# A change to a kernel

A Trainium2 kernel in Tile for eight cores. Each change is traced through the code before it is run; then its result is given, and at the end why.

## The inputs

From the reference program:

~~~python
kernel_name = 'mk_seq_postln_d1_jaxref_r4_f0510f'
~~~

The reference program's inputs, by name, type and shape, before any split over the cores:

~~~text
L0_attn_x: bfloat16 [16, 512, 256]
L0_attn_in_w: bfloat16 [1024, 256]
L0_attn_conv_w: bfloat16 [512, 1, 4]
L0_attn_conv_b: bfloat16 [512]
L0_attn_xproj_w: bfloat16 [48, 512]
L0_attn_dt_w: bfloat16 [512, 16]
L0_attn_dt_b: bfloat16 [512]
L0_attn_A_log: bfloat16 [512, 16]
L0_attn_D: bfloat16 [512]
L0_attn_out_w: bfloat16 [256, 512]
L0_ffn_w1_w: bfloat16 [1024, 256]
L0_ffn_w1_s: bfloat16 [1024]
L0_ffn_w2_w: bfloat16 [1024, 256]
L0_ffn_w2_s: bfloat16 [1024]
L0_ffn_h1_w: bfloat16 [1024, 1024]
L0_ffn_h1_s: bfloat16 [1024]
L0_ffn_h2_w: bfloat16 [1024, 1024]
L0_ffn_h2_s: bfloat16 [1024]
L0_ffn_w3_w: bfloat16 [256, 1024]
L0_ffn_w3_s: bfloat16 [256]
~~~

## The kernel

This version passes the check below. Lines that stand in the diff are not repeated here, as marked.

~~~python
import concourse.bass as bass
from concourse import mybir
ACT = mybir.ActivationFunctionType
ALU = mybir.AluOpType
BF = mybir.dt.bfloat16
F16 = mybir.dt.float16
F32 = mybir.dt.float32
# ... lines 8 to 20 stand in the diff
    nc = tc.nc
    x = ins["L0_attn_x"]
    xtok = x.rearrange("b t d -> (b t) d")
    pools = []
    def mk(name, bufs, space=None):
        p = tc.tile_pool(name=name, bufs=bufs) if space is None else tc.tile_pool(name=name, bufs=bufs, space=space)
# ... lines 27 to 38 stand in the diff
    ms.__enter__()
# ... lines 40 to 96 stand in the diff
    st8 = {}
    out_wT = cst.tile([128, 4, 256], BF, name="out_wT")
    w1T = cst.tile([128, 2, 1024], BF, name="w1T")
    w2T = cst.tile([128, 2, 1024], BF, name="w2T")
    h1T = cst.tile([128, 8, 1024], BF, name="h1T")
    h2T = cst.tile([128, 8, 1024], BF, name="h2T")
    w3T = cst.tile([128, 8, 256], BF, name="w3T")
    xn = cst.tile([128, 8, 256], BF, name="xn")
    s3 = cst.tile([128, 256], BF, name="s3")
    fv = {}
    def load_t(lst):
        for t, key, nk in lst:
# ... lines 109 to 133 stand in the diff
                    for k in range(2):
                        nc.tensor.matmul(p[:, jj, :], lhsT=in_wT[:, k, j * 128:(j + 1) * 128], rhs=xT[:, k, tok], start=k == 0, stop=k == 1)
                dst = xx[b][:, 2 * jp:2 * jp + 2, 3 + t0:3 + t0 + T]
                if first and jp == 0:
                    nc.vector.tensor_copy(out=dst, in_=p[:])
                else:
                    nc.scalar.activation(dst, p[:], ACT.Copy)
            return run
        def conv(jp):
            def run():
                p = ps.tile([128, 2, T], F32, name="p")
                for jj in range(2):
                    j = jp * 2 + jj
                    for k in range(4):
                        nc.tensor.matmul(p[:, jj, :], lhsT=cdiag[:, j, k, :], rhs=xx[b][:, j, t0 + k:t0 + k + T], start=k == 0, stop=k == 3)
                for jj in range(2):
                    j = jp * 2 + jj
                    nc.scalar.activation(u[:, j, :], p[:, jj, :], ACT.Silu, bias=conv_b[:, j:j + 1])
            return run
        def gate(jp):
            def run():
                p = ps.tile([128, 2, T], F32, name="p")
                for jj in range(2):
                    j = 4 + jp * 2 + jj
                    for k in range(2):
                        nc.tensor.matmul(p[:, jj, :], lhsT=in_wT[:, k, j * 128:(j + 1) * 128], rhs=xT[:, k, tok], start=k == 0, stop=k == 1)
# ... lines 160 to 179 stand in the diff
                    nc.tensor.matmul(p[:, jj, :], lhsT=dt_wT[:, j * 128:(j + 1) * 128], rhs=xd[0:16, :], start=True, stop=True)
# ... lines 181 to 280 stand in the diff
        for i, s_ in enumerate(srcs):
            st = wk.tile([128, 6], F32, name="st")
            nc.vector.bn_stats(out=st[:], in_=s_)
            nc.vector.bn_aggr(out=mv[:, i, :], in_=st[:])
        ve = wk.tile([128, k], F32, name="ve")
        nc.vector.tensor_scalar(ve[:], mv[:, :, 1], 1e-5, None, ALU.add)
        y0 = wk.tile([128, k], F32, name="y0")
        nc.vector.tensor_scalar(y0[:].bitcast(I32), ve[:].bitcast(I32), 1, None, ALU.logical_shift_right)
        nc.vector.tensor_scalar(y0[:].bitcast(I32), y0[:].bitcast(I32), -1, 0x5F3759DF, ALU.mult, ALU.add)
        tt = wk.tile([128, k], F32, name="tt")
        for _ in range(2):
            nc.vector.tensor_mul(tt[:], y0[:], y0[:])
            nc.vector.scalar_tensor_tensor(tt[:], tt[:], -0.5, ve[:], ALU.mult, ALU.mult)
            nc.vector.scalar_tensor_tensor(y0[:], tt[:], 1.5, y0[:], ALU.add, ALU.mult)
# ... lines 295 to 322 stand in the diff
                for pp, wT in ((p1, w1T), (p2, w2T)):
                    for mm in range(2):
                        m = mp * 2 + mm
                        for k in range(2):
                            nc.tensor.matmul(pp[:, mm, :], lhsT=wT[:, k, m * 128:(m + 1) * 128], rhs=x1T[:, k, :], start=k == 0, stop=k == 1)
                for mm in range(2):
                    m = mp * 2 + mm
                    nc.scalar.activation(sl[:, mm, :], p1[:, mm, :], ACT.Silu, scale=fv["w1"][:, m:m + 1])
                f[mp] = (p2, sl)
            return run
        def f0b(mp):
            def run():
# ... lines 335 to 422 stand in the diff
~~~

## The check

Each version is built for the chip and then run in the instruction-level simulator with its race detector on. The run must end, and the outputs must be finite and agree with the reference within bounds. A version can fail by a data race, a semaphore race, a deadlock, NaN or inf, wrong values, a read of memory that it has not written, or a refusal by the build. The simulator fills memory that was never written with NaN and refuses most reads of bytes that still belong to an earlier tile. Tile gives a tile its slot at its first write; tiles of one tag take their slots in the order in which the code first writes them, while other ready work may be reordered; a deadlock over slots is found when the kernel is built. The race detector takes semaphore waits and drains, with what follows from them, as order. Queue order serves between TensorE's matmuls and transposes, except in the row-tile case below; on another engine it does not order a compute instruction's write after an earlier compute instruction's read, whatever the distance. It also counts as data races, when nothing orders them, two engines on one PSUM bank and 32-partition quadrant, reads included; two matmuls from different row tiles of one tiling mode into one bank and quadrant; and two Pool instructions in which different Q7 cores both read or both write the same 16 partitions, the cores being counted from each operand's start partition. A wait on an engine's compute instruction covers its earlier compute instructions. Most reads of SBUF or PSUM bytes last written under another tensor's name are refused, padding included.

## Change 1, to the kernel above

~~~diff
--- before.py
+++ after.py
@@ -8,13 +8,12 @@
 F32R = mybir.dt.float32r
 I32 = mybir.dt.int32
 N = 16
-T = 256
-G = 4
-NA = 8
-CHUNKS = [(0, 0), (0, 256), (1, 0), (1, 256)]
-BMODE = ["pe", "dve", "pe", "dve"]
-PE_N = [n for n in range(N) if BMODE[n // G] == "pe"]
-DV_S = [s for s in range(N // G) if BMODE[s] != "pe"]
+E = 512
+NA = 16
+LAG = 3
+CHUNKS = [(0, 0, 256), (0, 256, 256), (1, 0, 256), (1, 256, 128), (1, 384, 128)]
+PE_N = [0, 1, 2, 3, 4, 5, 6, 7, 8, 9, 10, 11]
+DV_N = [n for n in range(N) if n not in PE_N]
 def input_shard_spec():
     return {"L0_attn_x": (("core_a", "core_b", "hbm"), None, None)}
 def kernel(tc, ins, outs):
@@ -27,12 +26,12 @@
         pools.append(p)
         return p.__enter__()
     cst = mk("cst", 1)
-    hb = mk("hb", 4)
+    hb = mk("hb", 6)
     wk = mk("wk", 2)
     w1p = mk("w1p", 1)
     dr = mk("dr", 2, bass.MemoryType.DRAM)
-    psb = mk("psb", 1, bass.MemoryType.PSUM)
-    psy = mk("psy", 2, bass.MemoryType.PSUM)
+    psb = mk("psb", 3, bass.MemoryType.PSUM)
+    psy = mk("psy", 1, bass.MemoryType.PSUM)
     ps = mk("ps", 4, bass.MemoryType.PSUM)
     ET = mybir.EngineType
     ms = tc.manual_schedule(engines={ET.Activation, ET.PE, ET.DVE, ET.Pool, ET.SP})
@@ -40,57 +39,49 @@
     xT = cst.tile([128, 2, 1024], BF, name="xT")
     in_wT = cst.tile([128, 2, 1024], BF, name="in_wT")
     for k in range(2):
-        nc.sync.dma_start_transpose(out=in_wT[:, k, :], in_=ins["L0_attn_in_w"][:, k * 128:(k + 1) * 128])
+        nc.sync.dma_start_transpose(out=in_wT[:, k, 0:512], in_=ins["L0_attn_in_w"][0:512, k * 128:(k + 1) * 128])
         nc.sync.dma_start_transpose(out=xT[:, k, :], in_=xtok[:, k * 128:(k + 1) * 128])
+    for k in range(2):
+        nc.sync.dma_start_transpose(out=in_wT[:, k, 512:1024], in_=ins["L0_attn_in_w"][512:1024, k * 128:(k + 1) * 128])
     cw_b = cst.tile([128, 4, 4], BF, name="cw_b")
     nc.gpsimd.dma_start(out=cw_b[:], in_=ins["L0_attn_conv_w"][:, :, :].rearrange("(o p) a k -> p o (a k)", p=128))
+    ones = cst.tile([128, 512], BF, name="ones")
+    nc.vector.memset(ones[:], 1.0)
+    ident = cst.tile([128, 128], BF, name="ident")
+    nc.gpsimd.affine_select(out=ident[:], in_=ones[:, 0:128], pattern=[[-1, 128]], compare_op=ALU.is_equal, fill=0.0, base=0, channel_multiplier=1)
     xpr = cst.tile([48, 512], BF, name="xpr")
     nc.gpsimd.dma_start(out=xpr[:], in_=ins["L0_attn_xproj_w"][:, :])
-    dtw = cst.tile([128, 4, 16], BF, name="dtw")
-    nc.gpsimd.dma_start(out=dtw[:], in_=ins["L0_attn_dt_w"][:, :].rearrange("(o p) r -> p o r", p=128))
-    ones = cst.tile([128, 128], BF, name="ones")
-    nc.gpsimd.memset(ones[:], 1.0)
-    ident = cst.tile([128, 128], BF, name="ident")
-    nc.gpsimd.affine_select(out=ident[:], in_=ones[:], pattern=[[-1, 128]], compare_op=ALU.is_equal, fill=0.0, base=0, channel_multiplier=1)
-    identr = cst.tile([128, 128], F32R, name="identr")
-    nc.vector.tensor_copy(out=identr[:], in_=ident[:])
-    def vec(name, key, nb):
+    def vecl(name, key, nb):
         t = cst.tile([128, nb], BF, name=name + "_b")
         nc.gpsimd.dma_start(out=t[:], in_=ins[key][:].rearrange("(o p) -> p o", p=128), allow_slow_non_contiguous=True)
         f = cst.tile([128, nb], F32, name=name)
-        nc.vector.tensor_copy(out=f[:], in_=t[:])
-        return f
-    conv_b = vec("conv_b", "L0_attn_conv_b", 4)
-    dt_b = vec("dt_b", "L0_attn_dt_b", 4)
+        def cp(eng=nc.vector):
+            eng.tensor_copy(out=f[:], in_=t[:])
+        return f, cp
+    conv_b, cp_cb = vecl("conv_b", "L0_attn_conv_b", 4)
+    dtw = cst.tile([128, 4, 16], BF, name="dtw")
+    nc.gpsimd.dma_start(out=dtw[:], in_=ins["L0_attn_dt_w"][:, :].rearrange("(o p) r -> p o r", p=128))
+    dt_b, cp_dt = vecl("dt_b", "L0_attn_dt_b", 4)
     al = cst.tile([128, 4, 16], BF, name="al")
     nc.gpsimd.dma_start(out=al[:], in_=ins["L0_attn_A_log"][:, :].rearrange("(o p) n -> p o n", p=128))
-    Dv = vec("Dv", "L0_attn_D", 4)
+    Dv, cp_D = vecl("Dv", "L0_attn_D", 4)
+    pw = ps.tile([128, 512], F32, name="p")
+    for _ in range(18):
+        nc.tensor.matmul(pw[:], lhsT=ones[:, 0:128], rhs=ones[:], start=True, stop=True)
     cw = cst.tile([128, 4, 4], F32, name="cw")
     nc.vector.tensor_copy(out=cw[:], in_=cw_b[:])
-    A = cst.tile([128, 4, 16], F32, name="A")
-    nc.scalar.activation(A[:], al[:], ACT.Exp)
-    nc.vector.tensor_scalar(A[:], A[:], -1.0, None, ALU.mult)
     cdiag = cst.tile([128, 4, 4, 128], BF, name="cdiag")
-    Ddiag = cst.tile([128, 4, 128], BF, name="Ddiag")
     for j in range(4):
         for k in range(4):
             nc.vector.tensor_scalar(cdiag[:, j, k, :], ident[:], cw[:, j, k:k + 1], None, ALU.mult)
-    for j in range(4):
-        nc.gpsimd.tensor_scalar(Ddiag[:, j, :], ident[:], Dv[:, j:j + 1], None, ALU.mult)
+    A = cst.tile([128, 4, 16], F32, name="A")
+    Ddiag = cst.tile([128, 4, 128], BF, name="Ddiag")
+    identr = cst.tile([128, 128], F32R, name="identr")
     xprojT = cst.tile([128, 4, 48], BF, name="xprojT")
     dt_wT = cst.tile([16, 512], BF, name="dt_wT")
-    pt = ps.tile([128, 4, 48], BF, name="p")
-    for k in range(4):
-        nc.tensor.transpose(pt[:, k, :], xpr[:, k * 128:(k + 1) * 128], ident[0:48, 0:48])
-    nc.vector.tensor_copy(out=xprojT[:], in_=pt[:])
-    pt = ps.tile([16, 512], BF, name="p")
-    for k in range(4):
-        nc.tensor.transpose(pt[:, k * 128:(k + 1) * 128], dtw[:, k, :], ident[:])
-    nc.vector.tensor_copy(out=dt_wT[:], in_=pt[:])
     abufs = []
     for i in range(NA):
-        t = cst.tile([128, G, T], BF, name=f"a{i}")
-        nc.gpsimd.memset(t[:, :, 0:1], 0.0)
+        t = cst.tile([128, E], BF, name=f"a{i}")
         abufs.append(t)
     hprev = cst.tile([128, 4, 16], F32, name="hprev")
     xx = {}
@@ -109,25 +100,29 @@
             for k in range(nk):
                 nc.sync.dma_start_transpose(out=t[:, k, :], in_=ins[f"L0_{key}_w"][:, k * 128:(k + 1) * 128])
     def pre(ci):
-        b, t0 = CHUNKS[ci]
+        b, t0, T = CHUNKS[ci]
         tok = slice(b * 512 + t0, b * 512 + t0 + T)
+        NB = T // 128
         d = st8[ci] = {}
         first = ci == 0
         u = d["u"] = wk.tile([128, 4, T], F16, name="u")
         g = d["g"] = wk.tile([128, 4, T], BF, name="g")
         dl = d["dl"] = wk.tile([128, 4, T], F16, name="dl")
         v = d["v"] = wk.tile([128, 4, T], BF, name="v")
-        vT = d["vT"] = wk.tile([128, 2, 512], BF, name="vT")
-        dB = d["dB"] = wk.tile([128, 2, len(PE_N), 128], F16, name="dB")
-        BT = wk.tile([128, 2, 16], F32, name="BT")
+        vT = d["vT"] = wk.tile([128, NB, 512], BF, name="vT")
+        dB = d["dB"] = wk.tile([128, NB, len(PE_N), 128], F16, name="dB")
+        BT = wk.tile([128, NB, 16], F32, name="BT")
         xd = wk.tile([48, T], F16, name="xd")
         eng = nc.vector if first else nc.gpsimd
+        f = {}
         def xxm():
             if t0 == 0:
                 xx[b] = w1p.tile([128, 4, 515], F16, name="xx")
                 eng.memset(xx[b][:, :, 0:3], 0.0)
         def proj(jp):
             def run():
+                if jp == 0:
+                    xxm()
                 p = ps.tile([128, 2, T], F32, name="p")
                 for jj in range(2):
                     j = jp * 2 + jj
@@ -160,20 +155,35 @@
                 nc.scalar.activation(g[:, 2 * jp:2 * jp + 2, :], p[:], ACT.Silu)
             return run
         def xdbl():
-            p = ps.tile([48, T], F32, name="p")
+            p = f["xd"] = ps.tile([48, T], F32, name="p")
             for j in range(4):
                 nc.tensor.matmul(p[:], lhsT=xprojT[:, j, :], rhs=u[:, j, :], start=j == 0, stop=j == 3)
-            nc.vector.tensor_copy(out=xd[:], in_=p[:])
+        def xdbl2():
+            nc.vector.tensor_copy(out=xd[:], in_=f["xd"][:])
             scr = dr.tile([48, T], F16, name="scr")
             nc.sync.dma_start(out=scr[:], in_=xd[:])
             Cb = d["Cb"] = wk.tile([128, N, T], F16, name="Cb")
-            Bb = d["Bb"] = wk.tile([128, len(DV_S), G, T], F16, name="Bb")
-            for s in range(N // G):
-                nc.sync.dma_start(out=Cb[:, s * G:(s + 1) * G, :], in_=scr[32 + s * G:32 + (s + 1) * G, :].unsqueeze(0).broadcast_to([128, G, T]))
-                if s in DV_S:
-                    nc.sync.dma_start(out=Bb[:, DV_S.index(s), :, :], in_=scr[16 + s * G:16 + (s + 1) * G, :].unsqueeze(0).broadcast_to([128, G, T]))
-        def delta():
-            for jp in range(2):
+            nc.sync.dma_start(out=Cb[:, 0:4, :], in_=scr[32:36, :].unsqueeze(0).broadcast_to([128, 4, T]))
+            nc.sync.dma_start(out=Cb[:, 4:8, :], in_=scr[36:40, :].unsqueeze(0).broadcast_to([128, 4, T]))
+            if DV_N:
+                Bb = d["Bb"] = wk.tile([128, len(DV_N), T], F16, name="Bb")
+                nc.sync.dma_start(out=Bb[:], in_=scr[16 + DV_N[0]:17 + DV_N[-1], :].unsqueeze(0).broadcast_to([128, len(DV_N), T]))
+            nc.sync.dma_start(out=Cb[:, 8:16, :], in_=scr[40:48, :].unsqueeze(0).broadcast_to([128, 8, T]))
+        def pbt():
+            pB = f["pB"] = ps.tile([128, NB, 16], F32, name="p")
+            for tb in range(NB):
+                for j in range(4):
+                    nc.tensor.matmul(pB[:, tb, :], lhsT=u[:, j, tb * 128:(tb + 1) * 128], rhs=xprojT[:, j, 16:32], start=j == 0, stop=j == 3)
+        def pbt2():
+            nc.vector.tensor_copy(out=BT[:], in_=f["pB"][:])
+        def diag(i0):
+            def run():
+                for tb in range(NB):
+                    n0 = PE_N[i0]
+                    eng.tensor_mul(dB[:, tb, i0:i0 + 4, :], ident[:].unsqueeze(1).broadcast_to([128, 4, 128]), BT[:, tb, n0:n0 + 4].unsqueeze(2).broadcast_to([128, 4, 128]))
+            return run
+        def delta(jp):
+            def run():
                 p = ps.tile([128, 2, T], F32, name="p")
                 for jj in range(2):
                     j = jp * 2 + jj
@@ -181,100 +191,113 @@
                 for jj in range(2):
                     j = jp * 2 + jj
                     nc.scalar.activation(dl[:, j, :], p[:, jj, :], ACT.Softplus, bias=dt_b[:, j:j + 1])
-            if not first:
-                eng.tensor_mul(v[:], dl[:], u[:])
-            pB = ps.tile([128, 2, 16], F32, name="p")
-            for tb in range(2):
-                for j in range(4):
-                    nc.tensor.matmul(pB[:, tb, :], lhsT=u[:, j, tb * 128:(tb + 1) * 128], rhs=xprojT[:, j, 16:32], start=j == 0, stop=j == 3)
-            nc.vector.tensor_copy(out=BT[:], in_=pB[:])
-        def diag():
-            for i0 in range(0, len(PE_N), G):
-                for tb in range(2):
-                    n0 = PE_N[i0]
-                    eng.tensor_mul(dB[:, tb, i0:i0 + G, :], ident[:].unsqueeze(1).broadcast_to([128, G, 128]), BT[:, tb, n0:n0 + G].unsqueeze(2).broadcast_to([128, G, 128]))
-        def vtr():
-            if first:
-                for jp in range(2):
-                    eng.tensor_mul(v[:, 2 * jp:2 * jp + 2, :], dl[:, 2 * jp:2 * jp + 2, :], u[:, 2 * jp:2 * jp + 2, :])
-            for tb in range(2):
-                p = ps.tile([128, 512], BF, name="p")
-                for j in range(4):
-                    nc.tensor.transpose(p[:, j * 128:(j + 1) * 128], v[:, j, tb * 128:(tb + 1) * 128], ident[:])
-                nc.vector.tensor_copy(out=vT[:, tb, :], in_=p[:])
+            return run
+        def vmul(jp):
+            def run():
+                eng.tensor_mul(v[:, 2 * jp:2 * jp + 2, :], dl[:, 2 * jp:2 * jp + 2, :], u[:, 2 * jp:2 * jp + 2, :])
+            return run
+        def vtr(jp):
+            def run():
+                p = f["v", jp] = ps.tile([128, NB, 256], BF, name="p")
+                for tb in range(NB):
+                    for jj in range(2):
+                        nc.tensor.transpose(p[:, tb, jj * 128:(jj + 1) * 128], v[:, 2 * jp + jj, tb * 128:(tb + 1) * 128], ident[:])
+            return run
+        def vtr2(jp):
+            def run():
+                nc.vector.tensor_copy(out=vT[:, :, jp * 256:(jp + 1) * 256], in_=f["v", jp][:])
+            return run
         def a0f():
             if t0 > 0:
                 a0 = wk.tile([128, 4, 16], F32, name="a0")
-                nc.vector.tensor_mul(a0[:], A[:], dl[:, :, 0:1].broadcast_to([128, 4, 16]))
+                nc.gpsimd.tensor_mul(a0[:], A[:], dl[:, :, 0:1].broadcast_to([128, 4, 16]))
                 nc.scalar.activation(a0[:], a0[:], ACT.Exp)
                 d["a0"] = a0
-        return [(3, xxm), (3, proj(0)), (3, proj(1)), (4, conv(0)), (5, conv(1)), (5, gate(0)), (6, gate(1)),
-                (7, xdbl), (7, delta), (8, diag), (8, vtr), (9, a0f)]
-    STEPS = [(ci, j, s) for ci in range(len(CHUNKS)) for j in range(4) for s in range(N // G)]
-    SPC = 4 * (N // G)
-    bbs, hs, yps, c0s = {}, {}, {}, {}
+        if first:
+            return locals()
+        c = T / 256
+        return dict(
+            a=[(530 * c, 0, proj(0), []), (530 * c, 0, proj(1), [])],
+            b=[(1100 * c, 0, conv(0), []), (1100 * c, 0, conv(1), []), (530 * c, 0, gate(0), []), (530 * c, 0, gate(1), [])],
+            c=[(530 * c, 1, xdbl, [(1, xdbl2)]), (300, 0, pbt, [(1, pbt2), (2, diag(0)), (3, diag(4)), (4, diag(8))][:2 + len(PE_N) // 4]),
+               (530 * c, 2, lambda: (delta(0)(), delta(1)()), [(1, vmul(0)), (1, vmul(1)), (2, a0f)])],
+            d=[(300 * c, 4, vtr(0), [(1, vtr2(0))]), (300 * c, 0, vtr(1), [(1, vtr2(1))])])
+    STEPS = [(ci, j, n0) for ci, (b, t0, T) in enumerate(CHUNKS) for j in range(4) for n0 in range(0, N, E // T)]
+    bbs, hs, c0s = {}, {}, {}
     nexp = [0]
+    lastT = {}
     def exps(i):
-        ci, j, s = STEPS[i]
+        ci, j, n0 = STEPS[i]
+        T = CHUNKS[ci][2]
         a = abufs[i % NA]
-        for q in range(G):
-            n = s * G + q
-            nc.scalar.activation(a[:, q, 1:], st8[ci]["dl"][:, j, 1:], ACT.Exp, scale=A[:, j, n:n + 1])
+        if lastT.get(i % NA) != T:
+            lastT[i % NA] = T
+            nc.gpsimd.memset(a[:].rearrange("p (g t) -> p g t", t=T)[:, :, 0:1], 0.0)
+        for q in range(E // T):
+            n = n0 + q
+            nc.scalar.activation(a[:, q * T + 1:(q + 1) * T], st8[ci]["dl"][:, j, 1:], ACT.Exp, scale=A[:, j, n:n + 1])
     def fill(limit):
         while nexp[0] < min(limit, len(STEPS)):
+            if "dl" not in st8.get(STEPS[nexp[0]][0], {}):
+                break
             exps(nexp[0])
             nexp[0] += 1
     def bpe(i):
-        if i >= len(STEPS):
+        if i >= len(STEPS) or i in bbs:
             return
-        ci, j, s = STEPS[i]
+        ci, j, n0 = STEPS[i]
+        T = CHUNKS[ci][2]
         d = st8[ci]
-        if BMODE[s] == "pe":
-            bb = bbs[i] = psb.tile([128, G, T], F32, name="pb")
-            for q in range(G):
-                for tb in range(2):
-                    nc.tensor.matmul(bb[:, q, tb * 128:(tb + 1) * 128], lhsT=d["vT"][:, tb, j * 128:(j + 1) * 128], rhs=d["dB"][:, tb, PE_N.index(s * G + q), :], start=True, stop=True)
+        if n0 in PE_N:
+            bb = bbs[i] = psb.tile([128, E // T, T], F32, name="pb")
+            for q in range(E // T):
+                for tb in range(T // 128):
+                    nc.tensor.matmul(bb[:, q, tb * 128:(tb + 1) * 128], lhsT=d["vT"][:, tb, j * 128:(j + 1) * 128], rhs=d["dB"][:, tb, PE_N.index(n0 + q), :], start=True, stop=True)
     def scan(i):
-        ci, j, s = STEPS[i]
+        ci, j, n0 = STEPS[i]
+        b, t0, T = CHUNKS[ci]
+        G = E // T
         d = st8[ci]
-        t0 = CHUNKS[ci][1]
-        n0 = s * G
         a = abufs[i % NA]
-        if s == 0 and t0 > 0:
+        if n0 == 0 and t0 > 0:
             c0s[j] = wk.tile([128, 16], F32, name="c0")
             nc.vector.tensor_mul(c0s[j][:], hprev[:, j, :], d["a0"][:, j, :])
-        if BMODE[s] == "pe":
+        if n0 in PE_N:
             bb = bbs[i]
         else:
             bb = hb.tile([128, G, T], BF, name="bb")
-            nc.vector.tensor_mul(bb[:], d["Bb"][:, DV_S.index(s), :, :], d["v"][:, j, :].unsqueeze(1).broadcast_to([128, G, T]))
+            i0 = DV_N.index(n0)
+            nc.vector.tensor_mul(bb[:], d["Bb"][:, i0:i0 + G, :], d["v"][:, j, :].unsqueeze(1).broadcast_to([128, G, T]))
         if t0 > 0:
             nc.vector.tensor_add(bb[:, :, 0], bb[:, :, 0], c0s[j][:, n0:n0 + G])
         h = hs[i] = hb.tile([128, G, T], F32R, name="h")
-        nc.vector.tensor_tensor_scan(h[:].rearrange("p a b -> p (a b)"), a[:].rearrange("p a b -> p (a b)"), bb[:].rearrange("p a b -> p (a b)"), 0.0, ALU.mult, ALU.add)
-        if t0 == 0:
+        nc.vector.tensor_tensor_scan(h[:].rearrange("p a b -> p (a b)"), a[:], bb[:].rearrange("p a b -> p (a b)"), 0.0, ALU.mult, ALU.add)
+        if t0 + T < 512:
             nc.gpsimd.tensor_copy(out=hprev[:, j, n0:n0 + G], in_=h[:, :, T - 1])
         nc.gpsimd.tensor_mul(h[:], h[:], d["Cb"][:, n0:n0 + G, :])
+    ypt = psy.tile([128, 2, 256], F32, name="yp")
     def nsum(i):
         if i < 0 or i >= len(STEPS):
             return
-        ci, j, s = STEPS[i]
+        ci, j, n0 = STEPS[i]
+        T = CHUNKS[ci][2]
         d = st8[ci]
-        if s == 0:
-            yps[j] = psy.tile([128, T], F32, name="yp")
-            nc.tensor.matmul(yps[j][:], lhsT=Ddiag[:, j, :], rhs=d["u"][:, j, :], start=True, stop=False)
-        for q in range(G):
-            nc.tensor.matmul(yps[j][:], lhsT=identr[:], rhs=hs[i][:, q, :], start=False, stop=s * G + q == N - 1)
+        yp = ypt[:, j % 2, 0:T]
+        if n0 == 0:
+            nc.tensor.matmul(yp, lhsT=Ddiag[:, j, :], rhs=d["u"][:, j, :], start=True, stop=False)
+        for q in range(E // T):
+            nc.tensor.matmul(yp, lhsT=identr[:], rhs=hs[i][:, q, :], start=False, stop=n0 + q == N - 1)
     def gatey(i):
         if i < 0 or i >= len(STEPS):
             return
-        ci, j, s = STEPS[i]
-        if s != N // G - 1:
+        ci, j, n0 = STEPS[i]
+        T = CHUNKS[ci][2]
+        if n0 + E // T != N:
             return
         d = st8[ci]
         if j == 0:
             d["yg"] = wk.tile([128, 4, T], BF, name="yg")
-        nc.vector.tensor_mul(d["yg"][:, j, :], yps[j][:], d["g"][:, j, :])
+        nc.vector.tensor_mul(d["yg"][:, j, :], ypt[:, j % 2, 0:T], d["g"][:, j, :])
     def layernorm(srcs, dsts):
         k = len(srcs)
         mv = wk.tile([128, k, 2], F32, name="mv")
@@ -295,28 +318,34 @@
         for i in range(k):
             nc.vector.tensor_scalar(dsts[i], srcs[i], mv[:, i, 0:1], y0[:, i:i + 1], ALU.subtract, ALU.mult)
     def post(ci):
-        b, t0 = CHUNKS[ci]
+        b, t0, T = CHUNKS[ci]
         q0 = (b * 512 + t0) // 128
+        NB = T // 128
+        c = T / 256
         d = st8[ci]
-        x1 = wk.tile([128, 2, 256], BF, name="x1")
+        x1 = wk.tile([128, NB, 256], BF, name="x1")
         x1T = wk.tile([128, 2, T], BF, name="x1T")
-        h0 = wk.tile([128, 8, T], BF, name="hh")
         f = {}
         def op1():
-            p = f["op"] = ps.tile([128, 2, 256], F32, name="p")
-            for q in range(2):
+            p = f["op"] = ps.tile([128, NB, 256], F32, name="p")
+            for q in range(NB):
                 nc.tensor.matmul(p[:, q, :], lhsT=ident[:], rhs=xn[:, q0 + q, :], start=True, stop=False)
                 for j in range(4):
                     nc.tensor.matmul(p[:, q, :], lhsT=d["yg"][:, j, q * 128:(q + 1) * 128], rhs=out_wT[:, j, :], start=False, stop=j == 3)
-            layernorm([p[:, q, :] for q in range(2)], [x1[:, q, :] for q in range(2)])
+        def ln1():
+            p = f["op"]
+            layernorm([p[:, q, :] for q in range(NB)], [x1[:, q, :] for q in range(NB)])
         def op2():
-            pt = ps.tile([128, 2, T], BF, name="p")
+            pt = f["op"] = ps.tile([128, 2, T], BF, name="p")
             for k in range(2):
-                for q in range(2):
+                for q in range(NB):
                     nc.tensor.transpose(pt[:, k, q * 128:(q + 1) * 128], x1[:, q, k * 128:(k + 1) * 128], ident[:])
-            nc.vector.tensor_copy(out=x1T[:], in_=pt[:])
+        def op3():
+            nc.vector.tensor_copy(out=x1T[:], in_=f["op"][:])
         def f0a(mp):
             def run():
+                if mp == 0:
+                    f["h"] = wk.tile([128, 8, T], BF, name="hh")
                 p1 = ps.tile([128, 2, T], F32, name="p")
                 p2 = ps.tile([128, 2, T], F32, name="p")
                 sl = wk.tile([128, 2, T], BF, name="sl")
@@ -335,88 +364,194 @@
                 p2, sl = f[mp]
                 for mm in range(2):
                     m = mp * 2 + mm
-                    nc.vector.scalar_tensor_tensor(h0[:, m, :], p2[:, mm, :], fv["w2"][:, m:m + 1], sl[:, mm, :], ALU.mult, ALU.mult)
-            return run
-        f["h"] = h0
-        def fha(wT, mp):
+                    nc.vector.scalar_tensor_tensor(f["h"][:, m, :], p2[:, mm, :], fv["w2"][:, m:m + 1], sl[:, mm, :], ALU.mult, ALU.mult)
+            return run
+        def fha(wT, m):
             def run():
                 src = f["h"]
-                p = f[mp] = ps.tile([128, 2, T], F32, name="p")
-                for mm in range(2):
-                    m = mp * 2 + mm
-                    for k in range(8):
-                        nc.tensor.matmul(p[:, mm, :], lhsT=wT[:, k, m * 128:(m + 1) * 128], rhs=src[:, k, :], start=k == 0, stop=k == 7)
+                if m % 2 == 0:
+                    f[m // 2] = ps.tile([128, 2, T], F32, name="p")
+                p = f[m // 2]
+                for k in range(8):
+                    nc.tensor.matmul(p[:, m % 2, :], lhsT=wT[:, k, m * 128:(m + 1) * 128], rhs=src[:, k, :], start=k == 0, stop=k == 7)
             return run
         def fhb(nm):
             def run():
                 dst = wk.tile([128, 8, T], BF, name="hh")
-                for mp in range(4):
-                    for mm in range(2):
-                        m = mp * 2 + mm
-                        nc.scalar.activation(dst[:, m, :], f[mp][:, mm, :], ACT.Gelu, scale=fv[nm][:, m:m + 1])
+                for m in range(8):
+                    nc.scalar.activation(dst[:, m, :], f[m // 2][:, m % 2, :], ACT.Gelu, scale=fv[nm][:, m:m + 1])
                 f["h"] = dst
             return run
-        mine = wk.tile([128, 2, 256], BF, name="mine")
+        mine = wk.tile([128, NB, 256], BF, name="mine")
         def fin1():
             src = f["h"]
-            p = f["op"] = ps.tile([128, 2, 256], F32, name="p")
-            for q in range(2):
+            p = f["op"] = ps.tile([128, NB, 256], F32, name="p")
+            for q in range(NB):
                 nc.tensor.matmul(p[:, q, :], lhsT=ident[:], rhs=x1[:, q, :], start=True, stop=False)
                 for k in range(8):
                     nc.tensor.matmul(p[:, q, :], lhsT=src[:, k, q * 128:(q + 1) * 128], rhs=w3T[:, k, :], start=False, stop=k == 7)
         def fin2():
             p = f["op"]
-            layernorm([p[:, q, :] for q in range(2)], [mine[:, q, :] for q in range(2)])
+            layernorm([p[:, q, :] for q in range(NB)], [mine[:, q, :] for q in range(NB)])
         def fin3():
-            every = w1p.tile([128, 8, 2, 256], BF, name="every")
+            every = w1p.tile([128, 8, NB, 256], BF, name="every")
             with tc.collective(replica_groups=[list(range(8))], shared_outs=[every[:]], sems=1) as cc:
                 (recv,) = cc.sems
                 cc.remote_dma_broadcast_einops(every[:].rearrange("p r o d -> p r (o d)"), mine[:].rearrange("p o d -> p (o d)"), remote_sem=recv, repeat="R p f -> S p R f")
                 cc.wait_inc(recv, 16, acquire=[every[:]])
             of = outs[0].rearrange("(r b) (o p) d -> b p r o d", r=8, p=128)
-            o0 = t0 // 128
-            for hh in range(2):
-                nc.sync.dma_start(out=of[b, :, :, o0 + hh, :], in_=every[:, :, hh, :])
-        r = [(2, op1), (3, op2), (4, f0a(0)), (5, f0a(1)), (5, f0b(0)), (6, f0a(2)), (6, f0b(1)), (7, f0a(3)), (7, f0b(2)), (8, f0b(3)),
-             (9, fha(h1T, 0)), (10, fha(h1T, 1)), (10, fha(h1T, 2)), (11, fha(h1T, 3)), (11, fhb("h1")),
-             (12, fha(h2T, 0)), (13, fha(h2T, 1)), (13, fha(h2T, 2)), (14, fha(h2T, 3)), (14, fhb("h2")),
-             (15, fin1), (16, fin2), (18, fin3)]
-        return r
-    for _, f in pre(0):
-        f()
-        if f.__name__ == "xdbl":
-            load_t(((out_wT, "attn_out", 4), (w1T, "ffn_w1", 2), (w2T, "ffn_w2", 2), (h1T, "ffn_h1", 8), (h2T, "ffn_h2", 8), (w3T, "ffn_w3", 8)))
-            nc.gpsimd.dma_start(out=xn[:], in_=xtok.rearrange("(o p) d -> p o d", p=128))
-            for nm in ("w1", "w2", "h1", "h2"):
-                fv[nm] = vec("s" + nm, f"L0_ffn_{nm}_s", 8)
-            nc.gpsimd.dma_start(out=s3[:], in_=ins["L0_ffn_w3_s"][:].unsqueeze(0).broadcast_to([128, 256]))
+            for q in range(NB):
+                nc.sync.dma_start(out=of[b, :, :, t0 // 128 + q, :], in_=every[:, :, q, :])
+        def fh(wT, nm, gap):
+            r = [(1050 * c, gap if m == 0 else 0, fha(wT, m), []) for m in range(8)]
+            r.append((0, 0, fhb(nm), []))
+            return r
+        return dict(
+            a=[(1330 * c, 0, op1, [(1, ln1)]), ],
+            b=[(300, 4, op2, [(1, op3)])],
+            c=[(1050 * c, 2 if mp == 0 else 0, f0a(mp), [(1, f0b(mp))]) for mp in range(4)],
+            d=fh(h1T, "h1", 2) + fh(h2T, "h2", 2) + [(2360 * c, 1, fin1, [(1, fin2), (5, fin3)])])
+    QON, QOFF, DONE = "qon", "qoff", "done"
+    L = pre(0)
+    nc.gpsimd.memset(abufs[0][:].rearrange("p (g t) -> p g t", t=CHUNKS[0][2])[:, :, 0:1], 0.0)
+    pt = ps.tile([128, 4, 48], BF, name="p")
+    pt2 = ps.tile([16, 512], BF, name="p")
+    L["proj"](0)()
+    L["proj"](1)()
+    cp_cb()
+    for k in range(4):
+        nc.tensor.transpose(pt[:, k, :], xpr[:, k * 128:(k + 1) * 128], ident[0:48, 0:48])
+    L["conv"](0)()
+    nc.vector.tensor_copy(out=xprojT[:], in_=pt[:])
+    L["conv"](1)()
+    for k in range(4):
+        nc.tensor.transpose(pt2[:, k * 128:(k + 1) * 128], dtw[:, k, :], ident[:])
+    nc.vector.tensor_copy(out=dt_wT[:], in_=pt2[:])
+    nc.scalar.activation(A[:], al[:], ACT.Exp) if False else None
+    L["gate"](0)()
+    L["xdbl"]()
+    L["xdbl2"]()
+    L["pbt"]()
+    L["gate"](1)()
+    cp_dt()
+    L["delta"](0)()
+    L["delta"](1)()
+    L["pbt2"]()
+    L["diag"](0)()
+    L["vmul"](0)()
+    L["vmul"](1)()
+    L["vtr"](0)()
+    L["vtr2"](0)()
+    L["vtr"](1)()
+    L["vtr2"](1)()
+    nc.scalar.activation(A[:], al[:], ACT.Exp)
+    nc.vector.tensor_scalar(A[:], A[:], -1.0, None, ALU.mult)
+    for i0 in range(4, len(PE_N), 4):
+        L["diag"](i0)()
+    cp_D(nc.gpsimd)
+    for j in range(4):
+        nc.gpsimd.tensor_scalar(Ddiag[:, j, :], ident[:], Dv[:, j:j + 1], None, ALU.mult)
+    nc.vector.tensor_copy(out=identr[:], in_=ident[:])
+    load_t(((out_wT, "attn_out", 4), (w1T, "ffn_w1", 2), (w2T, "ffn_w2", 2), (h1T, "ffn_h1", 8), (h2T, "ffn_h2", 8), (w3T, "ffn_w3", 8)))
+    cps = []
+    nc.gpsimd.dma_start(out=xn[:], in_=xtok.rearrange("(o p) d -> p o d", p=128))
+    for nm in ("w1", "w2", "h1", "h2"):
+        fv[nm], cp = vecl("s" + nm, f"L0_ffn_{nm}_s", 8)
+        cps.append(cp)
+    nc.gpsimd.dma_start(out=s3[:], in_=ins["L0_ffn_w3_s"][:].unsqueeze(0).broadcast_to([128, 256]))
     NCH = len(CHUNKS)
-    sched = {}
-    sched.setdefault(16, []).append(lambda: nc.vector.tensor_mul(w3T[:], w3T[:], s3[:].unsqueeze(1).broadcast_to([128, 8, 256])))
     NST = len(STEPS)
-    fill(NA - 1)
+    start_of = {}
+    for i, (ci, j, n0) in enumerate(STEPS):
+        start_of.setdefault(ci, i)
+    queue = []
+    delayed = {}
+    state = dict(quiet=False, budget=0.0, rate=0.0, last=0)
+    def push(ci):
+        q = []
+        po = post(ci - 1) if ci > 0 else None
+        pr = pre(ci + 1) if ci + 1 < NCH else None
+        e = dict(a=[], b=[], c=[], d=[])
+        po = po or e
+        pr = pr or e
+        if ci == 1:
+            for cp in cps:
+                cp(nc.gpsimd)
+            q.append((0, 0, lambda: nc.vector.tensor_mul(w3T[:], w3T[:], s3[:].unsqueeze(1).broadcast_to([128, 8, 256])), []))
+        q += po["a"] + pr["a"] + po["b"]
+        q.append(QON)
+        cs = po["c"]
+        bs = pr["b"]
+        for k in range(max(len(cs), len(bs))):
+            q += bs[k:k + 1] + cs[k:k + 1]
+        q += pr["c"]
+        q.append(QOFF)
+        q += pr["d"] + [DONE] + po["d"]
+        queue.extend(q)
+        n = len([1 for s_ in STEPS if s_[0] == ci]) if ci < NCH else 1
+        tot = sum(x[0] for x in queue if not isinstance(x, str))
+        state["rate"] = tot / max(1, n * 0.62)
+        state["budget"] = 0.0
+    def pump(i, drain=False):
+        while queue:
+            it = queue[0]
+            if isinstance(it, str):
+                queue.pop(0)
+                if it != DONE:
+                    state["quiet"] = it == QON
+                elif drain == DONE:
+                    return
+                continue
+            cost, gap, fn, fol = it
+            if not drain and (i - state["last"] < gap or state["budget"] < 0):
+                break
+            queue.pop(0)
+            fn()
+            state["last"] = i
+            state["budget"] -= cost
+            for dly, f2 in fol:
+                if drain:
+                    f2()
+                else:
+                    delayed.setdefault(i + dly, []).append(f2)
+    fill(NA)
     bpe(0)
-    QUIET = {4, 5, 6, 7, 11, 14}
-    for i in range(NST + 24):
-        ci, off = divmod(i, SPC)
-        if off == 0:
-            if 0 < ci <= NCH:
-                for o, f in post(ci - 1):
-                    sched.setdefault(i + o, []).append(f)
-        if off == 3 and ci + 1 < NCH:
-            for o, f in pre(ci + 1):
-                sched.setdefault(ci * SPC + o, []).append(f)
-        if i < NST:
-            if off not in QUIET or ci == 0:
-                fill(i + NA)
-            if i > 0:
-                bpe(i) if i not in bbs else None
-            scan(i)
-            bpe(i + 1) if i + 1 < NST and BMODE[STEPS[i + 1][2]] == "pe" and BMODE[STEPS[i][2]] != "pe" else None
-        nsum(i - 2)
-        gatey(i - 3)
-        for f in sched.get(i, ()):
+    bpe(1)
+    pend = {}
+    for i in range(NST):
+        ci = STEPS[i][0]
+        if i == start_of[ci]:
+            pend[i + (LAG + 2 if ci else 2)] = ci
+        if i == start_of[ci] and i and (DONE in queue or "a0" in [k for k in ()]):
+            pump(i, DONE)
+        if i == start_of[ci]:
+            for k in sorted(delayed):
+                for f in delayed.pop(k):
+                    f()
+        scan(i)
+        bpe(i + 1)
+        bpe(i + 2)
+        nsum(i - LAG)
+        gatey(i - LAG - 1)
+        for f in delayed.pop(i, ()):
             f()
+        if i in pend:
+            push(pend[i])
+        state["budget"] = min(state["budget"] + state["rate"], 3000)
+        pump(i)
+        if not state["quiet"]:
+            fill(i + 1 + NA)
+    for i in range(NST, NST + LAG + 2):
+        nsum(i - LAG)
+        gatey(i - LAG - 1)
+        for f in delayed.pop(i, ()):
+            f()
+        pump(i, True)
+    for i in sorted(delayed):
+        for f in delayed[i]:
+            f()
+    push(NCH)
+    pump(NST + 100, True)
     ms.__exit__(None, None, None)
     for p in reversed(pools):
         p.__exit__(None, None, None)
~~~

### Trace

1. Hunks in order.
 - Constants: `E = 512`, `NA = 16`, `LAG = 3`, five chunks, the last two with T=128; PE_N is 0..11, DV_N 12..15.
 - Pools: hb 4→6, psb 1→3, psy 2→1.
 - Setup: split weight transposes, `ones` widened and memset on VectorE, deferred casts through `vecl`, 18 warm-up matmuls, `abufs` flattened to [128, 512].
 - `pre`: T per chunk, work split into closures, a dict of queued items instead of a list of steps.
 - `exps`, `fill`, `bpe`, `scan`, `nsum`, `gatey`: per-chunk T, one shared tile `ypt`.
 - `post`: NB = T // 128, `hh` taken in f0a(0), fha per m.
 - Driver: hand-ordered prologue, then `queue`, `delayed`, `push`, `pump`, `pend`.

2. PSUM banks. `pb` is [128, E//T, T] fp32 = 512 words, one bank, times 3. `ypt` is 2×256 fp32, one bank. `ps` has 4. Total 8, closed. A single matmul writes at most 512 columns.

3. Shared `ypt`. Group j writes half j%2, and start=True clears the written bits of the whole bank (the Trainium skill's PSUM page). Do two groups overlap? nsum runs in step order, and group j ends with stop at n0+q==15 before group j+1 starts. Only bits are cleared, so the finished half stays readable. VectorE's gatey read shares the bank with TensorE, inside one tensor, which Tile serialises by bank. Closed.

4. SBUF. abufs stay at 16 KiB, hb falls from 24 to 18 KiB, dB grows by 2 KiB per slot while Bb shrinks by 2 KiB, `ones` adds 768 bytes. Growth is negative overall, closed.

5. Indices. With T=256 a step takes 2 states, so n0 = 0,2..14 and there are 32 steps per chunk. With T=128 it takes 4, so n0 = 0,4,8,12 and there are 16. Starts are 0, 32, 64, 96, 112, and NST = 128. DV steps are n0=12,14 or 12; Bb rows are scr[28:32]. Cb loads cover 0:4, 4:8, 8:16. Closed.

6. Column 0 of each abuf segment. exps re-zeroes it when `lastT` changes: T=256 zeroes 0 and 256, T=128 zeroes 0, 128, 256, 384. exps then writes q*T+1 to (q+1)*T. Every byte is written, closed.

7. Does `quiet` starve a scan? Between QON and QOFF no fill runs. First trip: push(0) at i=2. Costs are a 1060, b 3260, c 1360, d 600, total 6280, so the rate is 6280/19.84 ≈ 316. Pump 2 issues proj(0), pump 3 proj(1), pump 4 has a negative budget, pump 5 meets QON. The last fill was at i=4, so exps 0..20 exist. delta is popped once 316·k reaches about 5150, k=17, i=18, and QOFF follows at once. scan(21) then has its exps. This first trip closes.

8. Does fill read `dl` too early? Its guard is `if "dl" not in st8.get(STEPS[nexp[0]][0], {})`. That key is set by `dl = d["dl"] = wk.tile(...)`, which runs when `pre(ci)` is called, inside push. The writer is `nc.scalar.activation(dl[:, j, :], p[:, jj, :], ACT.Softplus, ...)` in delta, run much later from the queue. The guard therefore tests that the tile object exists, not that it has been written. What remains is whether the look-ahead reaches the next chunk between push and delta while quiet is False.

9. Long chunks. push(0) is at 2, and fill(i+17) reaches step 32 only from i=16, when quiet is already on, up to QOFF at 18, after delta. For push(1) at 37, chunk 2 starts at 64, so the look-ahead touches it from i=48. Before QON lie op1, two proj and op2 with a gap of 4, a little after 41. For these chunks the quiet span plausibly masks the guard's weakness.

10. Short chunk 3, start 96, next start 112. `pend[i + (LAG + 2 if ci else 2)] = ci` gives push(3) at i=101. In steps 96..100, fill(i+17) asks for 113..117 but breaks at 112, because st8 has no key 4. So nexp = 112, at most, before i=101.

11. Iteration i=101. push(3) calls `pr = pre(ci + 1)`, that is pre(4), so st8[4]["dl"] now exists. The queue gains op1, proj(0), proj(1), op2 and only then QON. Could QON be passed in pump(101)? op2 carries gap 4: `i - state["last"] < gap`. op1 is queued in this same push, so it is popped no earlier than 101 and sets last to at least 101; op2 then waits to 105 or later. pump(101) is not a drain. QON is not reached.

12. Could quiet still be True from chunk 2's queue? At i=96, `pump(i, DONE)` runs if DONE is still queued, and DONE stands after QOFF. So by 101 chunk 2's QOFF has been popped, and quiet is False.

13. Then `fill(i + 1 + NA)` = fill(118) runs at i=101. If nexp is 112, exps(112) through exps(117) are issued: `nc.scalar.activation(a[:, q * T + 1:(q + 1) * T], st8[ci]["dl"][:, j, 1:], ACT.Exp, ...)` with ci=4. chunk 4's delta sits behind op1, proj, op2, conv, gate, xdbl and pbt, and op2 alone cannot come before 105. The reads stand before the only write of that tile in program order, on the same ScalarE stream.

14. Might nexp lag below 112 at 101, so that the loop does not get there? fill is a while loop to its limit, so one call covers any backlog, and st8[3] is complete. The call goes through to 117 regardless.

15. Does anything redo those exps? nexp has moved past them and exps is called nowhere else. Nor could a wait help: the write to `dl` is traced after the reads, so a tracked dependency makes the write wait for the read. `dl` is a two-slot tag last used by chunks 2 and 3; chunk 4's tile has no slot before its first write, so these reads find either nothing placed or bytes of an earlier tile.

16. f0a has gap 0 for mp>0, so several may share a pump with `sl` on two slots; the waiting ScalarE writes need f0b at the next step on VectorE, whose scan needs only work already issued. No cycle is seen. The four `p` tiles of fha are read by fhb before the next is taken. A drain at DONE runs before pending `delayed` items and could reorder a follow-up, but only if the queue is late; that is possible, not certain.

17. Weighing. The early read of chunk 4's `dl` follows from fixed numbers (push at 101, op2 at 105 or later, fill to 118) and does not depend on timing. The drain order is only a possibility. The forecast is a read of a tile not yet written, or of bytes still belonging to an earlier `dl`; a refusal while building, or a deadlock over the slot, is the less likely form of the same fault.

Verdict before the run: it reads memory that it has not written, or goes out of bounds (chance of passing: 7 in 100).

### Result

The version read memory that it had not written, or went out of bounds.

~~~text
concourse.bass_interp.WorkerFailure: Worker process crashed during simulation: 4 (exit code 1), 5 (exit code 1), 6 (exit code 1)
Worker 4 raised RuntimeError: Attempt to read data for sbuf tensor dl_2713 (id: 290) accessed memory that's potentially conflicting with
- dl_1034 (line 110, id: 135)
(The other workers' errors are in this exception's `raised`, and on stderr.)
~~~

## Trying a fix

Step 13 found it: `dl_2713` is by its place likely chunk 4's tile, `dl_1034` chunk 2's in that slot. The slip recurs: `bpe(112)` runs at 110, before `vT` and `dB`; `vtr` drains at 112 before `vmul`; `scan(19)` precedes `exps(19)`. Reads must follow issued writers.

~~~diff
--- before.py
+++ after.py
@@ -192,4 +192,6 @@
                     j = jp * 2 + jj
                     nc.scalar.activation(dl[:, j, :], p[:, jj, :], ACT.Softplus, bias=dt_b[:, j:j + 1])
+                if jp == 1:
+                    d["dl_done"] = True
             return run
         def vmul(jp):
@@ -207,4 +209,6 @@
             def run():
                 nc.vector.tensor_copy(out=vT[:, :, jp * 256:(jp + 1) * 256], in_=f["v", jp][:])
+                if jp == 1:
+                    d["vT_done"] = True
             return run
         def a0f():
@@ -239,10 +243,10 @@
     def fill(limit):
         while nexp[0] < min(limit, len(STEPS)):
-            if "dl" not in st8.get(STEPS[nexp[0]][0], {}):
+            if "dl_done" not in st8.get(STEPS[nexp[0]][0], {}):
                 break
             exps(nexp[0])
             nexp[0] += 1
     def bpe(i):
-        if i >= len(STEPS) or i in bbs:
+        if i >= len(STEPS) or i in bbs or "vT_done" not in st8.get(STEPS[i][0], {}):
             return
         ci, j, n0 = STEPS[i]
@@ -523,10 +527,12 @@
         if i == start_of[ci]:
             pend[i + (LAG + 2 if ci else 2)] = ci
-        if i == start_of[ci] and i and (DONE in queue or "a0" in [k for k in ()]):
-            pump(i, DONE)
         if i == start_of[ci]:
             for k in sorted(delayed):
                 for f in delayed.pop(k):
                     f()
+        if i == start_of[ci] and i and DONE in queue:
+            pump(i, DONE)
+        fill(i + 1)
+        bpe(i)
         scan(i)
         bpe(i + 1)
~~~

Chunk 4's `delta` is issued at 111, so its exps follow. At 112 the flush issues `vmul` and the last `diag`, the drain then issues `vtr` and `vtr2`, and `bpe(112)` comes next. `fill(i + 1)` supplies `exps(19)`, missing because QON is popped at 3 and QOFF at 19. No space is added. The risk is a slot cycle where three `f0a` share a pump, but the scan between them and `f0b` needs only earlier work. Chance of passing: 77 in 100.

The patched version passed the check.

The run confirms that the patched order passes; the patched version was not run on a chip. The patch cures the fault. Chunk 4's exps now wait for 111, and `bpe(112)` loses its two-step look-ahead; flushing and draining two steps before the chunk's start, ahead of `bpe(i + 2)`, might keep it. The `bpe` guard, the flush before the drain and `fill(i + 1)` were not tested alone, so none of them is proven.

## Why change 1 failed

The rule that decides comes from the check as stated: most reads of bytes that still belong to an earlier tile are refused, this activation's among them. `wk.tile(...)` sets the key without a write. Before this, the missing `st8` key had stopped `fill` at step 112; for the earlier chunks, QON came before the look-ahead crossed over.

A chip's results would be wrong too (not run): by the code, the reads precede the only write, nothing recomputes those exps, and the decays would come from old bytes.

The trace in hindsight. Steps 10, 11 and 13 decided it, and their numbers recount correctly.

Step 7 is false: "pump 5 meets QON", "exps 0..20 exist", "i=18". Strings skip the budget test, so QON is popped at i=3. The last fill before that is at i=2 and gives exps 0..18. pbt goes at 17, so delta's gap of 2 puts it at 19, and step 9's "QOFF at 18" is false for the same reason: it is 19. "This first trip closes" is therefore false too: scan(19) is issued before exps(19) and reads the buffer that exps(3) filled.

Step 16's "possible, not certain" is also false, and so is step 17's "The drain order is only a possibility". delta goes at 111, so the drain at 112 issues `vtr` before the delayed `vmul`. The trace also passes over `bpe(i + 2)`, which at 110 reads chunk 4's `vT` before any write. The patched version orders all of these.

To carry over. When a look-ahead is guarded by a dictionary key, check whether the key is set when the tile object is created or only after its writer is issued. Replay the shortest chunk's push, gap and fill numbers.
